# A change to a kernel

A Trainium2 kernel in raw Bass. Each change is traced through the code before it is run; then its result is given, and at the end why.

## The inputs

From the reference program:

~~~python
kernel_name = 'mk_metaformer_d4_conv_nchw96_r4_1760fa'
~~~

The reference program's inputs, by name, type and shape:

~~~text
x: float32 [16, 24, 56, 56]
L0_conv_w_qkv: float32 [24, 288]
L0_conv_pos_emb: float32 [169, 3]
L0_conv_w_out: float32 [96, 24]
L0_conv_b_out: float32 [24]
L0_ffn_W1: float32 [96, 24]
L0_ffn_b1: float32 [96]
L0_ffn_W2: float32 [24, 96]
L0_ffn_b2: float32 [24]
L1_conv_in_proj_w: float32 [96, 24]
L1_conv_conv2d_w: float32 [48, 1, 3, 3]
L1_conv_m_in_proj_w: float32 [96, 48]
L1_conv_m_conv1d_w: float32 [48, 1, 3]
L1_conv_m_conv1d_b: float32 [48]
L1_conv_m_x_proj_w: float32 [35, 48]
L1_conv_m_dt_proj_w: float32 [48, 3]
L1_conv_m_dt_proj_b: float32 [48]
L1_conv_m_A_log: float32 [48, 16]
L1_conv_m_D: float32 [48]
L1_conv_m_out_proj_w: float32 [48, 48]
L1_conv_out_proj_w: float32 [24, 48]
L1_ffn_W1: float32 [96, 24]
L1_ffn_b1: float32 [96]
L1_ffn_W2: float32 [24, 96]
L1_ffn_b2: float32 [24]
L2_conv_xw: float32 [64, 24]
L2_conv_xb: float32 [64]
L2_conv_bcw: float32 [128, 24]
L2_conv_bcb: float32 [128]
L2_conv_dw: float32 [64, 24]
L2_conv_db: float32 [64]
L2_conv_yw: float32 [64, 64]
L2_conv_yb: float32 [64]
L2_conv_mw: float32 [64, 256]
L2_conv_mb: float32 [64]
L2_conv_gw: float32 [64, 256]
L2_conv_gb: float32 [64]
L2_conv_ow: float32 [24, 64]
L2_conv_ob: float32 [24]
L2_ffn_W1: float32 [96, 24]
L2_ffn_b1: float32 [96]
L2_ffn_W2: float32 [24, 96]
L2_ffn_b2: float32 [24]
L3_conv_W_is: float32 [96, 24, 1, 3]
L3_conv_b_is: float32 [96]
L3_conv_W_ss: float32 [96, 24, 3]
L3_conv_b_ss: float32 [96]
L3_ffn_W1: float32 [96, 24]
L3_ffn_b1: float32 [96]
L3_ffn_W2: float32 [24, 96]
L3_ffn_b2: float32 [24]
~~~

## The kernel

This version passes the check below. Parts that the changes do not touch are left out, as marked.

~~~python
from contextlib import ExitStack
import numpy as np
import concourse.bass as bass
from concourse import mybir
F32 = mybir.dt.float32
BF16 = mybir.dt.bfloat16
F16 = mybir.dt.float16
E5M2 = mybir.dt.float8e5
U8 = mybir.dt.uint8
ALU = mybir.AluOpType
ACT = mybir.ActivationFunctionType
AX = mybir.AxisListType
P = 128
IMAGES = 16
C = 24
SIDE = 56
PIXELS = SIDE * SIDE
G = 4
J = IMAGES // G
ROWS = 7
N = ROWS * SIDE
K = PIXELS // N
CHUNKS = J * K
PAD = SIDE + 2
PADDED = PAD * PAD + 4
NP_ = ROWS * PAD
HID = 4 * C
BANK = 512
# ... lines 29 to 37 left out
    def sbuf(self, name, shape, dt=F32):
        return self.ctx.enter_context(self.nc.sbuf_tensor(f"{self.tag}_{name}", shape, dt))
    def psum(self, name, shape, dt=F32):
        return self.ctx.enter_context(self.nc.psum_tensor(f"{self.tag}_{name}", shape, dt))
    def sem(self, name):
        handle = self.ctx.enter_context(self.nc.semaphore(f"{self.tag}_{name}"))
        self.numbers.append(handle.num)
        return handle
# ... lines 46 to 74 left out
        self.weights_in = buf.sem("weights_in")
        self.prepared = buf.sem("prepared")
UNROLL = 4
# ... lines 78 to 82 left out
        buf = Buffers(nc, ctx, f"f{layer + 1}")
# ... lines 84 to 99 left out
        gate = buf.sbuf("gate", [P, 4])
        gate_bf = buf.sbuf("gate_bf", [P, P], BF16)
        mixed = [buf.sbuf(f"mixed{p}", [P, N]) for p in range(UNROLL)]
# ... lines 103 to 141 left out
                def load(j, k, b):
                    c = j * K + k
                    reached(sp, ff["added"], c - UNROLL + 1 + fb)
                    for g in range(G):
                        rows = (mixed_dram[j + g * J, :, k * N:(k + 1) * N] if by_image
                                else mixed_dram[c + g * CHUNKS])
                        sp.dma_start(group_rows(mixed[b], g), rows
                                     ).then_inc(st.mixed_in[b], 16)
# ... lines 150 to 159 left out
                def store(c, j, k, p):
                    if last:
                        sp.wait_ge(ff["updated"], c + 1 + fb)
                        for g in range(G):
                            sp.dma_start(dram_rows(out_dram, j, g, k * N, N),
                                         group_rows(x, g)[:, bass.ds(c * N, N)]
                                         ).then_inc(st.stored[p], 16)
                    else:
                        sp.wait_ge(ln["normed"], c + 1 + nb)
                        for g in range(G):
                            sp.dma_start(dram_rows(normed_dram, j, g, k * NP_ + PAD, NP_),
                                         group_rows(staged[p], g).rearrange("c r q -> c (r q)")
                                         ).then_inc(st.stored[p], 16)
# ... lines 173 to 241 left out
                def slot(s, turn, u, on):
                    if on[0]:
                        quantize(s, u)
                    if on[1]:
                        rectify(s - 1, 0)
                    if on[2]:
                        round_result(s - 2)
                        add_bias(s - 2)
                    if on[1]:
                        rectify(s - 1, 1)
                        quantize_hidden(s - 1, (u - 1) % 2)
                    if not last and on[3]:
                        norm(s - lag, turn - int(u < lag), (u - lag) % UNROLL)
# ... lines 255 to 295 left out
                def slot(s, turn, u, on):
                    if on[0]:
                        inverse_deviation(ff, "ff", fb, eps_t, "quantized", s)
                    if on[1]:
                        round_hidden(s - 1, 0)
                    if not last and on[3]:
                        square(ln, "ln", nb, s - 3, u)
                    if on[1]:
                        round_hidden(s - 1, 1)
                    if has_next(s):
                        square(ff, "ff", fb, s + 1, u + 1)
                    if not last and on[3]:
                        inverse_deviation(ln, "ln", nb, eps_c, "normed", s - lag)
# ... lines 309 to 355 left out
                def slot(s, turn, u, on):
                    if on[1]:
                        hidden_units(s - 1, 0)
                        hidden_units(s - 1, 1)
                    if on[2]:
                        second_product(s - 2, u % 2)
                    if not last and on[3]:
                        subtract_mean(ln, "ln", nb, "updated", "normed", s - 3, u)
                    if has_next(s):
                        subtract_mean(ff, "ff", fb, "added", "quantized", s + 1, u + 1)
                    if not last and on[3]:
                        pe.wait_ge(ff["summed16"], (s - 1 if on[2] else CHUNKS) + fb)
                        variance(ln, "ln", nb, s - 3)
                    if has_next(s):
                        variance(ff, "ff", fb, s + 1)
                    if isinstance(s, int) and s < 2:
                        multiply_zeros(2)
# ... lines 373 to 377 left out
def first_norm_phase(nc, x, normed_dram, w):
    with ExitStack() as ctx:
        buf = Buffers(nc, ctx, "n0")
# ... lines 381 to 389 left out
        weights_in, edges, prepared = (buf.sem(n) for n in ("weights_in", "edges", "prepared"))
# ... lines 391 to 393 left out
        centred, squared, varied, logged, scaled, done = (buf.sem(n) for n in (
            "centred", "squared", "varied", "logged", "scaled", "done"))
        def columns(j):
            return slice(j * PIXELS, (j + 1) * PIXELS)
        with nc.Block() as block:
            @block.sync
            def _(sp):
# ... lines 401 to 408 left out
                rows = normed_dram.rearrange("b c n -> (b c) n").rearrange("(i r) n -> i r n", i=3)
# ... lines 410 to 472 left out
            def _(pe):
                pe.wait_ge(weights_in, 2 * 16)
# ... lines 475 to 493 left out
def program(nc, w, out):
    with ExitStack() as ctx:
        buf = Buffers(nc, ctx, "all")
        x = buf.sbuf("x", [P, J * PIXELS])
        normed = nc.dram_tensor("normed", [IMAGES, C, PADDED], F32, kind="Internal").ap()
        mixed = nc.dram_tensor("mixed", [IMAGES * K, C, N], F32, kind="Internal").ap()
# ... lines 500 to 503 left out
        by_image = nc.dram_tensor("by_image", [IMAGES, C, PIXELS], F32, kind="Internal").ap()
        for layer in range(LAYERS):
            whole = layer == 1
            mixers[layer](nc, w, x, normed, by_image if whole else mixed)
            feed_forward_phase(nc, x, by_image if whole else mixed, normed, out_rows, w, st, layer,
                               whole)
HEADS = 3
HEAD_DIM = 32
WIN = 7
T = WIN * WIN
TP = 64
# ... lines 515 to 524 stand in the diff
        wo = buf.sbuf("wo", [HEAD_DIM, HEADS, C])
        b_out = buf.sbuf("b_out", [C, 1])
# ... lines 527 to 534 stand in the diff
        top = [buf.sbuf(f"top{p}", [P, 2, 6]) for p in range(2)]
        prob = [buf.sbuf(f"prob{p}", [P, PAIRS * HEADS, TP]) for p in range(2)]
# ... lines 537 to 550 stand in the diff
        gated = buf.sem("gated")
        loaded = [buf.sem(f"loaded{p}") for p in range(2)]
        left = [buf.sem(f"left{p}") for p in range(2)]
        windowed, keyed, keys_sb, valued, vals_sb, scored, topped, shifted, exped, summed, \
            shared, normal, turned, pt_sb, pt2_sb, mixed_up, resulted = (
                buf.sem(n) for n in (
                    "windowed", "keyed", "keys_sb", "valued", "vals_sb", "scored", "topped",
# ... lines 558 to 567 left out
        with nc.Block() as block:
            @block.sync
            def _(sp):
                for tile, name in ((wq, "att_wq"), (wk, "att_wk"), (wv, "att_wv"), (wo, "att_wo"),
                                   (b_out, "att_b"), (ident, "ident")):
                    sp.dma_start(tile[:], w[name]).then_inc(weights_in, 16)
                sp.wait_ge(set_up, 4)
                for p in range(2):
                    sp.dma_start(xw[p][32:32 + T], w["att_onehot"]).then_inc(weights_in, 16)
                    sp.dma_start(keys[p][32:32 + T], w["att_bias"]).then_inc(weights_in, 16)
                with sp.Fori(0, IMAGES) as b:
# ... lines 579 to 588 stand in the diff
            @block.gpsimd
            def _(pool):
# ... lines 591 to 606 stand in the diff
                    pool.tensor_tensor(prob[p][:, :, 0:T], prob[p][:, :, 0:T],
                                       share[p][:].unsqueeze(2).to_broadcast(
                                           [P, PAIRS * HEADS, T]), ALU.mult).then_inc(normal, 1)
                windows(0, 0, 0)
                windows(1, 1, 0)
                with pool.Fori(0, chunks // 2 - 1) as t:
# ... lines 613 to 618 left out
            @block.tensor
            def _(pe):
                pe.wait_ge(weights_in, 10 * 16)
# ... lines 622 to 629 stand in the diff
                    reached(pe, keys_sb, c)
                    pe.matmul(ps_keys[0:96, 0:N], mkeys[:, 0:96], xw[p][:, :, 0:T], start=True,
                              stop=True).then_inc(keyed, 1)
# ... lines 633 to 642 stand in the diff
                    pe.wait_ge(keys_sb, c + 1)
                    reached(pe, shifted, c)
                    for win in range(WINS):
                        q, half = win // 2, win % 2
                        mm = pe.matmul(ps_scores[64 * half:64 * half + TP, q // 2,
                                                 (q % 2) * HT:(q % 2 + 1) * HT],
                                       xw[p][:, win, :], keys[p][:, win, :], start=True, stop=True)
                    mm.then_inc(scored, 1)
                def turn_probabilities(c, p):
                    pe.wait_ge(normal, c + 1)
                    reached(pe, pt_sb, c)
                    reached(pe, pt2_sb, c)
# ... lines 655 to 661 stand in the diff
                    pe.wait_ge(pt2_sb, c + 1)
# ... lines 663 to 674 stand in the diff
                        keys_product(s, p)
                        values_product(s, p)
                    if on[2]:
                        weigh_values(s - 2, p)
                    if on[0]:
                        scores(s, p)
                    if on[1]:
                        turn_probabilities(s - 1, 1 - p)
                pe.wait_ge(set_up, 9)
                slots(pe, slot)
            @block.scalar
            def _(act):
                act.wait_ge(set_up, 9)
# ... lines 688 to 695 left out
                def take_values(c, p):
                    act.wait_ge(valued, c + 1)
                    reached(act, mixed_up, c - 1)
                    act.activation(vals[p][:].rearrange("t w c -> t (w c)"),
                                   ps_vals[:, 0:WINS * 2 * C], ACT.Copy).then_inc(vals_sb, 1)
# ... lines 701 to 704 left out
                def take_turned(c, p):
                    act.wait_ge(turned, c + 1)
                    reached(act, mixed_up, c - 1)
                    act.activation(pt[p][:], ps_t[:], ACT.Copy).then_inc(pt_sb, 1)
                def store(c, p):
                    act.wait_ge(resulted, c + 1)
                    act.dma_start(mixed[c], result[p][:].rearrange("c r q -> c (r q)")
                                  ).then_inc(left[p], 16)
                def slot(s, p, turn, on):
                    if on[0]:
                        take_keys(s, p)
                        take_values(s, p)
                    if on[1]:
                        take_turned(s - 1, 1 - p)
                    if on[2]:
                        store(s - 2, p)
                    if on[0]:
                        exponentials(s, p)
                slots(act, slot)
            @block.vector
            def _(dve):
                for p in range(2):
                    dve.memset(xw[p][:], 0.0).then_inc(set_up, 1)
                    dve.memset(keys[p][:], 0.0).then_inc(set_up, 1)
                for p in range(2):
                    dve.memset(pt2[p][:], 0.0)
                    dve.memset(prob[p][:], 0.0).then_inc(set_up, 1)
                dve.memset(nvals[:], 0.0).then_inc(set_up, 1)
                dve.memset(gate[:], 0.0)
                dve.memset(mkeys[:], 0.0).then_inc(set_up, 1)
                dve.wait_ge(folded, 1)
                dve.wait_ge(set_up, 8)
                dve.tensor_scalar(
# ... lines 738 to 746 stand in the diff
                    dve.tensor_reduce(top[p][:], s, AX.X, ALU.max).then_inc(topped, 1)
                    dve.wait_ge(topped, c + 1)
                    reached(dve, turned, c - 1)
                    dve.tensor_tensor(
                        prob[p][:, :, 0:T].rearrange("i (b g) j -> i b g j", b=2), s,
                        top[p][:].unsqueeze(3).to_broadcast([P, 2, 6, T]), ALU.subtract
                    ).then_inc(shifted, 1)
# ... lines 754 to 760 stand in the diff
                                      ).then_inc(summed, 1)
                    dve.wait_ge(summed, c + 1)
                    dve.reciprocal(share[p][:], total[p][:]).then_inc(shared, 1)
# ... lines 764 to 773 stand in the diff
                        sums(s - 1, 1 - p)
                    if on[2]:
                        finish(s - 2, p, turn - 1)
                    if on[0]:
                        subtract_maximum(s, p)
                    if on[1]:
                        take_turned(s - 1, 1 - p)
                slots(dve, slot)
D = 2 * C
STATES = 16
DT_RANK = 3
SMALL = 2.0 ** -6
HALF = 64
# ... lines 787 to 790 left out
DB = D // 8
# ... lines 792 to 801 left out
def mamba_phase(nc, w, x, normed, mixed):
    with ExitStack() as ctx:
        buf = Buffers(nc, ctx, "mam")
# ... lines 805 to 819 left out
        ident = buf.sbuf("ident", [P, P])
# ... lines 821 to 861 left out
        (win_in, weights_in, folded, logged0, exp_a, prep, prepared) = (buf.sem(n) for n in (
            "win_in", "weights_in", "folded", "logged0", "exp_a", "prep", "prepared"))
# ... lines 864 to 869 left out
        left = [buf.sem(f"left{p}") for p in range(2)]
# ... lines 871 to 885 left out
        weighed, carried, clipped, sers, summed, gated = (buf.sem(n) for n in (
# ... lines 887 to 900 left out
        def done(i):
            return min(max(i, 0), ITEMS)
        def columns(stage):
            return slice(stage * MT, stage * MT + MT)
        def tap_rows(first, count, s, image):
            at = (8 * s + first // 3) * PAD + first % 3
# ... lines 907 to 916 left out
        with nc.Block() as block:
# ... lines 918 to 1316 left out
            def _(dve):
# ... lines 1318 to 1368 left out
                def scan(t, i):
                    p, pair = divmod(t, 8)
                    n = 2 * t + i
                    at = p % DB * STATES + 2 * pair + i
# ... lines 1373 to 1433 left out
                for q in range(DUOS):
                    dve.wait_ge(last_mixed, q + 1)
                    reached(dve, last_finished, q - 1)
                    dve.tensor_tensor(yi_last[q % 2][:], (ps_a, ps_b)[q % 2][:, 0:MT],
                                      g_last[q][:], ALU.mult).then_inc(last_gated, 1)
            @block.gpsimd
            def _(pool):
# ... lines 1441 to 1461 left out
                def series(m):
# ... lines 1463 to 1466 left out
                    pool.tensor_tensor(es[:], quad[:], es[:], ALU.mult).then_inc(sers, 1)
                def add_positive(m):
                    pool.wait_ge(sers, m + 1)
                    pool.tensor_tensor(es[:], es[:], rv[:], ALU.add).then_inc(summed, 1)
                def step_size(m):
# ... lines 1472 to 1474 left out
                    pool.tensor_tensor(dt[:], ln1[:], es[:], ALU.add).then_inc(dts, 1)
                def times_gate(r):
                    pool.wait_ge(yi_copied, r + 1)
                    pool.wait_ge(yg_in[r % 2], 48 * (r // 2 + 1))
                    pool.tensor_tensor(yi[:], yi[:], gt[r % 2][:], ALU.mult).then_inc(gated, 1)
# ... lines 1480 to 1498 left out
LAT = 64
DIRS = 4
BY_ROW, FORWARD = (0, 2), (0, 1)
ORDER = (0, 2, 1, 3)
def four_scan_phase(nc, w, x, normed, mixed):
    with ExitStack() as ctx:
        buf = Buffers(nc, ctx, "scan")
# ... lines 1506 to 1512 stand in the diff
        w_out = buf.sbuf("w_out", [P, LAT])
        b_out = buf.sbuf("b_out", [LAT, 1])
        small = buf.sbuf("small", [P, 16])
        xin = [buf.sbuf(f"xin{p}", [P, ROWS, PAD]) for p in range(2)]
# ... lines 1517 to 1520 left out
        cs = buf.sbuf("cs", [P, 2 * PIXELS])
        by_column = {name: buf.sbuf(f"{name}_by_column", [P, 2 * PIXELS])
# ... lines 1523 to 1529 stand in the diff
        ps_in = [buf.psum(f"ps_in{i}", [P, BANK]) for i in range(4)]
        ps_merged = [buf.psum(f"ps_merged{image}", [P, BANK]) for image in range(2)]
# ... lines 1532 to 1538 stand in the diff
             "sigmoided", "gated", "outed", "resulted"))
        U, DELTA, B_, C_ = range(4)
        counters = ((projected, 4), (sided, 4), (multiplied, 1), (fronted, 1), (turned, 1),
# ... lines 1542 to 1547 stand in the diff
                for k in range(K):
                    slot(f, b, half, k, k % 2, b is not None and not (first and k == 0))
            stage(0, None, 0)
            stage(1, 0, 1)
            if pairs > 2:
                with eng.Fori(0, pairs // 2 - 1) as i:
                    stage(i * 2 + 2, i * 2 + 1, 0)
                    stage(i * 2 + 3, i * 2 + 2, 1)
            stage(None, pairs - 1, 0)
            tail(pairs * K - 1, 1)
        IMAGE_0, IMAGE_1 = slice(0, LAT), slice(LAT, P)
        def ring(tile, half):
            return tile[:, half * PIXELS:(half + 1) * PIXELS]
        def in_order(tile, half, d, k):
            image = ring(tile, half)
            at = k if d in FORWARD else K - 1 - k
# ... lines 1564 to 1566 left out
        def scan_order(name, half, d, k):
            at = k if d in FORWARD else K - 1 - k
            tile = {"decay": decay, "drive": drive}[name] if d in BY_ROW else by_column[name]
            return ring(tile, half)[:, at * N:(at + 1) * N]
        def turned_rows(name, half, k):
            return ring(by_column[name], half).rearrange("p (x y) -> p y x", y=SIDE)[
                :, k * ROWS:(k + 1) * ROWS, :]
        with nc.Block() as block:
            @block.sync
            def _(sp):
                for tile, name in ((w_in, "ss_w_in"), (yw, "ss_yw"),
# ... lines 1578 to 1601 stand in the diff
            def _(pe):
# ... lines 1603 to 1609 stand in the diff
                            mm = pe.matmul(ps_in[1 + a][rows, 0:1], merge_t[:, a, d, :], yb[:],
                                           start=(d == 0), stop=(d == DIRS - 1))
                mm.then_inc(folded, 1)
                pe.wait_ge(prepared, 2)
                def tail(c, p):
                    pe.wait_ge(gated, done(c))
                    pe.wait_ge(resulted, c)
                    pe.matmul(ps_out[0:LAT, 0:N], w_out[:], prod[:], start=True, stop=True
                              ).then_inc(outed, 1)
                def slot(f, b, half, k, p, has_tail):
                    if f is not None:
                        c = f * K + k
                        pe.wait_ge(loaded[p], f * (K * 16) + (k // 2 * 32 + 32))
                        for i, read, count in (
                                (DELTA, sided, done(c - 1, 4) - 1), (U, multiplied, done(c - 1)),
                                (C_, sided, done(c - 1, 4)), (B_, fronted, done(c - 1))):
                            pe.wait_ge(read, count)
                            pe.matmul(ps_in[i][:, 0:N], w_in[:, i, :], xin[p][:, :, 1:SIDE + 1],
                                      start=True, stop=True).then_inc(projected, 1)
                    if b is None:
                        return
                    c = b * K + k
                    if has_tail:
                        tail(c - 1, 1 - p)
                    pe.wait_ge(gated, done(c - 1))
# ... lines 1635 to 1641 stand in the diff
            @block.scalar
            def _(act):
                act.wait_ge(weights_in, 11 * 16)
                act.wait_ge(prepared, 2)
                def open_gate(c, p):
# ... lines 1647 to 1664 stand in the diff
                def turn(c, half, k):
                    act.wait_ge(fronted, done(c))
                    act.activation(turned_rows("drive", half, k),
                                   ring(drive, half)[:, k * N:(k + 1) * N].rearrange(
                                       "p (y x) -> p y x", x=SIDE), ACT.Copy).then_inc(turned, 1)
                def slot(f, b, half, k, p, has_tail):
# ... lines 1671 to 1676 left out
                    if f is not None:
                        c = f * K + k
                        at = slice(k * N, (k + 1) * N)
                        if not isinstance(f, int) or f > 1:
                            act.wait_ge(weighed, done((f - 1) * K - 1, DIRS))
                        act.wait_ge(multiplied, done(c - 1))
                        act.wait_ge(projected, done(c - 1, 4) + 1)
# ... lines 1684 to 1690 left out
                        act.wait_ge(projected, done(c - 1, 4) + 3)
                        act.activation(ring(cs, half)[:, at], ps_in[C_][:, 0:N], ACT.Copy
                                       ).then_inc(sided, 1)
                    if has_tail:
                        store(b * K + k - 1, 1 - p)
                stages(act, slot, tail)
            @block.vector
# ... lines 1698 to 1707 stand in the diff
                dve.wait_ge(prepared, 1)
                for rows, other in ((IMAGE_0, IMAGE_1), (IMAGE_1, IMAGE_0)):
                    both = ps_in[0][rows, :].rearrange("i (a d o) -> i a d o", a=2, d=DIRS)
                    dve.tensor_copy(w_merge[rows, :, rows], both[:, 0])
                    dve.tensor_copy(w_merge[rows, :, other], both[:, 1])
                dve.tensor_tensor(merge_b[:, 0:1], merge_b[:, 0:1], ps_in[1][:, 0:1], ALU.add)
# ... lines 1714 to 1728 stand in the diff
                    out, before = h[p][:, n, :], zero[:]
                    if d not in FORWARD:
# ... lines 1731 to 1736 left out
                def share(f, k, p):
                    c = f * K + k
                    dve.wait_ge(sided, done(c - 1, 4) + 3)
                    dve.wait_ge(projected, done(c - 1, 4) + 2)
                    dve.tensor_tensor(ub[:], ps_in[U][:, 0:N], rest[:], ALU.mult
                                      ).then_inc(multiplied, 1)
                def drive_with(f, half, k, p):
                    c = f * K + k
                    dve.wait_ge(multiplied, done(c))
                    dve.wait_ge(projected, done(c, 4))
# ... lines 1747 to 1749 left out
                def slot(f, b, half, k, p, has_tail):
                    if b is not None:
                        c = b * K + k
                        dve.wait_ge(fronted, done(b * K + (K - 1)))
                        dve.wait_ge(scanned, done(c - 1, DIRS))
                        dve.wait_ge(weighed, done(c - 2, DIRS))
                        for n in range(3):
                            if n == 2:
                                dve.wait_ge(turned, done(b * K + (K - 1)))
                            scan(c, 1 - half, k, p, n)
                    if has_tail:
                        tail(b * K + k - 1, 1 - p)
                    if f is not None:
                        share(f, k, p)
                    if b is not None:
                        scan(c, 1 - half, k, p, 3)
                    if f is not None:
                        drive_with(f, half, k, p)
                stages(dve, slot, tail)
            @block.gpsimd
            def _(pool):
                def slot(f, b, half, k, p, has_tail):
# ... lines 1772 to 1782 stand in the diff
                            hd = hd.rearrange("p (x y) -> p x y", y=SIDE)
                            out = out.rearrange("p (x y) -> p x y", y=SIDE)
                        pool.tensor_tensor(out, hd, in_order(cs, 1 - half, d, k), ALU.mult
                                           ).then_inc(weighed, 1)
                stages(pool, slot, lambda c, p: None)
GATES = 4
PAIRED = GATES // 2
HALF_LANES = P // 2
LOADED = ((0, 10), (10, 30), (30, PAD))
def row_lstm_phase(nc, w, x, normed, mixed):
    with ExitStack() as ctx:
        buf = Buffers(nc, ctx, "lstm")
# ... lines 1795 to 1797 left out
        bias = buf.sbuf("bias", [P, 2])
# ... lines 1799 to 1804 left out
        opened = [buf.sbuf(f"opened{p}", [P, 2, J, SIDE]) for p in range(2)]
# ... lines 1806 to 1809 left out
        ps = [buf.psum(f"ps{p}", [P, PAIRED, 2, BANK]) for p in range(2)]
        x_weights_in, h_weights_in, biases_in, prepared, zeroed, stored, stored_last = (
            buf.sem(n) for n in ("x_weights_in", "h_weights_in", "biases_in", "prepared",
                                 "zeroed", "stored",
                                 "stored_last"))
        rows_in = [buf.sem(f"rows_in{part}") for part in range(len(LOADED))]
# ... lines 1816 to 1818 left out
        W = J * SIDE
        FORGET_INPUT, NEW_OUTPUT = 0, 1
        NEW, OUTPUT = 0, 1
# ... lines 1822 to 1828 left out
        def load_rows(eng, part):
            first, end = LOADED[part]
            at = slice(first * PAD, end * PAD)
            for g in range(G):
# ... lines 1833 to 1838 left out
                ).then_inc(rows_in[part], 16)
            last = IMAGES - 1
            lane = 32 * (G - 1)
            eng.dma_start(xs[lane:lane + C, J - 1, first:end, :].rearrange("c y q -> c (y q)"),
                          normed[last, :, at]).then_inc(rows_in[part], 16)
            eng.dma_start(xs[lane + C:lane + 32, J - 1, first:end, :].rearrange(
                "c y q -> c (y q)"), normed[0, 0:32 - C, at]).then_inc(rows_in[part], 16)
# ... lines 1846 to 1851 left out
        with nc.Block() as block:
# ... lines 1853 to 1875 left out
            def _(pe):
# ... lines 1877 to 1890 left out
                def row(y, p):
                    reached(pe, hidden, y)
                    for pair in range(PAIRED):
                        for tap in range(3):
                            for half, lanes in enumerate(LANES):
                                mm = pe.matmul(ps[p][:, pair, half, 0:W], w_h[lanes, tap, pair, :],
# ... lines 1897 to 1909 left out
            def _(act):
# ... lines 1911 to 1913 left out
                def row(y, p):
# ... lines 1915 to 1921 left out
                    for half, lanes in enumerate(LANES):
                        act.activation(new[p][LANES[1 - half]].rearrange("c j q -> c (j q)"),
                                       ps[p][lanes, NEW_OUTPUT, half, 0:W], ACT.Tanh,
                                       bias=bias[lanes, NEW:NEW + 1]).then_inc(tanhed, 1)
# ... lines 1926 to 1990 left out
    w.update(ff_w1=ff_w1, ff_w2=ff_w2, ff_b1=ff_b1, ff_b2=ff_b2)
# ... lines 1992 to 1995 left out
    at = np.array([[r, s] for r in range(WIN) for s in range(WIN)])
    dist = at[None] - at[:, None] + WIN - 1
    index = dist[:, :, 0] * (2 * WIN - 1) + dist[:, :, 1]
    bias = a["L0_conv_pos_emb"][index].transpose(0, 2, 1).reshape(T, 1, HT)
# ... lines 2000 to 2010 left out
    win = np.zeros((9, C, 2, P), f)
# ... lines 2012 to 2030 left out
        at = slice(HALF * i, HALF * i + D)
# ... lines 2032 to 2053 left out
    w_out, b_out = np.zeros((P, LAT), f), np.zeros((LAT, 1), f)
    for half in range(2):
        rows = slice(LAT * half, LAT * half + LAT)
# ... lines 2057 to 2075 left out
    for q, (gate, pair, shifted) in enumerate(((0, 0, 0), (1, 0, 1), (3, 1, 0), (2, 1, 1))):
# ... lines 2077 to 2107 left out
~~~

## The check

Each version is built for the chip and then run in the instruction-level simulator with its race detector on. The run must end, and the outputs must be finite and agree with the reference within bounds. A version can fail by a data race, a semaphore race, a deadlock, NaN or inf, wrong values, a read of memory that it has not written, or a refusal by the build. The simulator fills memory that was never written with NaN and refuses most reads of bytes that still belong to an earlier tile.

## Change 1, to the kernel above

~~~diff
--- before.py
+++ after.py
@@ -515,10 +515,13 @@
 WINS = SIDE // WIN
 PAIRS = WINS // 2
 HT = HEADS * T
+HALF_ROWS = P // 2
 def attention_phase(nc, w, x, normed, mixed):
     with ExitStack() as ctx:
         buf = Buffers(nc, ctx, "att")
         chunks = IMAGES * K
+        copies = (0, 96)
+        lower, upper = slice(0, HALF_ROWS), slice(HALF_ROWS, P)
         wq = buf.sbuf("wq", [HEAD_DIM, HEADS, C])
         wk = buf.sbuf("wk", [HEAD_DIM, HEADS, C])
         wv = buf.sbuf("wv", [HEAD_DIM, HEADS, C])
@@ -527,8 +530,8 @@
         ident = buf.sbuf("ident", [P, P])
         gate = buf.sbuf("gate", [P, 4])
         mkeys = buf.sbuf("mkeys", [P, P])
-        nvals = buf.sbuf("nvals", [P, 2, 2 * C])
-        rows_in = [buf.sbuf(f"rows_in{p}", [C, ROWS, PAD]) for p in range(2)]
+        nvals = buf.sbuf("nvals", [P, 2 * C])
+        rows_in = [buf.sbuf(f"rows_in{p}", [P, ROWS, PAD]) for p in range(2)]
         xw = [buf.sbuf(f"xw{p}", [P, WINS, TP]) for p in range(2)]
         keys = [buf.sbuf(f"keys{p}", [P, WINS, HT]) for p in range(2)]
         vals = [buf.sbuf(f"vals{p}", [P, WINS, 2 * C]) for p in range(2)]
@@ -537,14 +540,14 @@
         total = [buf.sbuf(f"total{p}", [P, PAIRS * HEADS]) for p in range(2)]
         share = [buf.sbuf(f"share{p}", [P, PAIRS * HEADS]) for p in range(2)]
         pt = [buf.sbuf(f"pt{p}", [P, PAIRS, P]) for p in range(2)]
-        pt2 = [buf.sbuf(f"pt2{p}", [P, PAIRS, P]) for p in range(2)]
+        pt2 = [buf.sbuf(f"pt2{p}", [P, PAIRS // 2, P]) for p in range(2)]
         result = [buf.sbuf(f"result{p}", [C, ROWS, SIDE]) for p in range(2)]
         ps_keys = buf.psum("ps_keys", [P, BANK])
         ps_vals = buf.psum("ps_vals", [P, BANK])
         ps_scores = buf.psum("ps_scores", [P, 2, BANK])
         ps_t = buf.psum("ps_t", [P, PAIRS, P])
-        ps_t2 = buf.psum("ps_t2", [P, PAIRS, P])
-        ps_out = buf.psum("ps_out", [P, BANK])
+        ps_t2 = buf.psum("ps_t2", [P, PAIRS // 2, P])
+        ps_out = buf.psum("ps_out", [P, 2, BANK])
         weights_in = buf.sem("weights_in")
         set_up = buf.sem("set_up")
         folded = buf.sem("folded")
@@ -579,10 +582,11 @@
                     with sp.Fori(0, K // 2) as t:
                         for p in range(2):
                             sp.wait_ge(windowed, b * K + t * 2)
-                            sp.dma_start(
-                                rows_in[p][:].rearrange("c r q -> c (r q)"),
-                                normed[b, :, bass.ds((t * 2 + p) * NP_ + PAD, NP_)]
-                            ).then_inc(loaded[p], 16)
+                            for at in copies:
+                                sp.dma_start(
+                                    rows_in[p][at:at + C].rearrange("c r q -> c (r q)"),
+                                    normed[b, :, bass.ds((t * 2 + p) * NP_ + PAD, NP_)]
+                                ).then_inc(loaded[p], 16)
                 sp.wait_ge(weights_in, 10 * 16)
                 for p in range(2):
                     sp.wait_ge(left[p], 16 * chunks // 2)
@@ -591,16 +595,18 @@
                 pool.wait_ge(weights_in, 10 * 16)
                 pool.wait_ge(set_up, 9)
                 def windows(c, p, turn):
-                    pool.wait_ge(loaded[p], turn * 16 + 16)
+                    pool.wait_ge(loaded[p], turn * 32 + 32)
                     reached(pool, scored, c - 1)
                     reached(pool, gated, c)
                     pool.tensor_tensor(gate[:, 2:3], gate[:, 0:1], gate[:, 1:2], ALU.add
                                        ).then_inc(gated, 1)
-                    src = rows_in[p][:, :, 1:SIDE + 1].rearrange("c r (w s) -> c w r s", w=WINS)
-                    dst = xw[p][0:C, :, 0:T].rearrange("c w (r s) -> c w r s", r=WIN)
-                    for half in range(2):
-                        o = pool.tensor_copy(dst[:, 4 * half:4 * half + 4],
-                                             src[:, 4 * half:4 * half + 4])
+                    for at in copies:
+                        src = rows_in[p][at:at + C, :, 1:SIDE + 1].rearrange(
+                            "c r (w s) -> c w r s", w=WINS)
+                        dst = xw[p][at:at + C, :, 0:T].rearrange("c w (r s) -> c w r s", r=WIN)
+                        for half in range(2):
+                            o = pool.tensor_copy(dst[:, 4 * half:4 * half + 4],
+                                                 src[:, 4 * half:4 * half + 4])
                     o.then_inc(windowed, 1)
                 def normalize(c, p):
                     pool.wait_ge(shared, c + 1)
@@ -622,8 +628,9 @@
                 for h in range(HEADS):
                     pe.matmul(ps_keys[0:C, 32 * h:32 * h + C], wk[:, h, :], wq[:, h, :],
                               start=True, stop=True)
-                    mm = pe.matmul(ps_vals[0:C, C * h:C * h + C], wv[:, h, :], wo[:, h, :],
-                                   start=True, stop=True)
+                    for at in copies:
+                        mm = pe.matmul(ps_vals[at:at + C, C * h:C * h + C], wv[:, h, :],
+                                       wo[:, h, :], start=True, stop=True)
                 mm.then_inc(folded, 1)
                 def keys_product(c, p):
                     pe.wait_ge(windowed, c + 1)
@@ -633,10 +640,10 @@
                 def values_product(c, p):
                     reached(pe, vals_sb, c)
                     for win in range(WINS):
-                        for half in range(2):
+                        for half, at in enumerate(copies):
                             mm = pe.matmul(ps_vals[64 * half:64 * half + TP,
                                                    win * 2 * C:(win + 1) * 2 * C],
-                                           xw[p][:, win, :], nvals[:, half, :],
+                                           xw[p][at:at + 32, win, :], nvals[at:at + 32, :],
                                            start=True, stop=True)
                     mm.then_inc(valued, 1)
                 def scores(c, p):
@@ -655,7 +662,12 @@
                     for q in range(PAIRS):
                         pe.transpose(ps_t[:, q, :], prob[p][:, 3 * q:3 * q + 2, :].rearrange(
                             "i h j -> i (h j)"), ident[:])
-                        mm = pe.transpose(ps_t2[0:TP, q, :], prob[p][:, 3 * q + 2, :], ident[:])
+                        rows = (lower, upper)[q // 2]
+                        if q < PAIRS // 2:
+                            pe.transpose(ps_t2[rows, q % 2, :], prob[p][:, 3 * q + 2, :], ident[:])
+                        else:
+                            mm = pe.matmul(ps_t2[rows, q % 2, :], prob[p][:, 3 * q + 2, :],
+                                           ident[:], start=True, stop=True)
                     mm.then_inc(turned, 1)
                 def weigh_values(c, p):
                     pe.wait_ge(pt_sb, c + 1)
@@ -663,12 +675,17 @@
                     reached(pe, resulted, c)
                     for win in range(WINS):
                         q, half = win // 2, win % 2
-                        cols = slice(win * T, (win + 1) * T)
-                        pe.matmul(ps_out[0:C, cols], vals[p][:, win, 0:C],
+                        cols = slice(win % 4 * T, win % 4 * T + T)
+                        pe.matmul(ps_out[0:C, q // 2, cols], vals[p][:, win, 0:C],
                                   pt[p][:, q, 64 * half:64 * half + T], start=True, stop=False)
-                        mm = pe.matmul(ps_out[0:C, cols], vals[p][:, win, C:2 * C],
-                                       pt2[p][:, q, 64 * half:64 * half + T], start=False,
-                                       stop=True)
+                    for first in range(WINS // 2):
+                        for bank, rows in enumerate((lower, upper)):
+                            win = first + 4 * bank
+                            q, half = win // 2, win % 2
+                            cols = slice(first * T, first * T + T)
+                            mm = pe.matmul(ps_out[0:C, bank, cols], vals[p][rows, win, C:2 * C],
+                                           pt2[p][rows, q % 2, 64 * half:64 * half + T],
+                                           start=False, stop=True)
                     mm.then_inc(mixed_up, 1)
                 def slot(s, p, turn, on):
                     if on[0]:
@@ -738,9 +755,12 @@
                     mkeys[0:C, 0:96].rearrange("c (h k) -> c h k", h=HEADS)[:, :, 0:C],
                     ps_keys[0:C, 0:96].rearrange("c (h k) -> c h k", h=HEADS)[:, :, 0:C],
                     float(HEAD_DIM) ** -0.5, None, ALU.mult)
-                dve.tensor_copy(nvals[0:C, 0, 0:C], ps_vals[0:C, 0:C])
-                dve.tensor_copy(nvals[0:C, 0, C:2 * C], ps_vals[0:C, 2 * C:3 * C])
-                dve.tensor_copy(nvals[0:C, 1, 0:C], ps_vals[0:C, C:2 * C]).then_inc(set_up, 1)
+                for half, at in enumerate(copies):
+                    dve.tensor_copy(nvals[at:at + C, 0:C],
+                                    ps_vals[at:at + C, C * half:C * half + C])
+                    made = dve.tensor_copy(nvals[at:at + C, C:2 * C],
+                                           ps_vals[at:at + C, 2 * C:3 * C])
+                made.then_inc(set_up, 1)
                 def subtract_maximum(c, p):
                     dve.wait_ge(scored, c + 1)
                     s = ps_scores[:, :, 0:2 * HT].rearrange("i b (g j) -> i b g j", j=T)
@@ -754,7 +774,7 @@
                 def take_turned(c, p):
                     dve.wait_ge(turned, c + 1)
                     reached(dve, mixed_up, c - 1)
-                    dve.tensor_copy(pt2[p][0:TP], ps_t2[0:TP]).then_inc(pt2_sb, 1)
+                    dve.tensor_copy(pt2[p][:], ps_t2[:]).then_inc(pt2_sb, 1)
                 def sums(c, p):
                     dve.wait_ge(exped, c + 1)
                     dve.tensor_reduce(total[p][:], prob[p][:, :, 0:T], AX.X, ALU.add
@@ -764,10 +784,14 @@
                 def finish(c, p, n_left):
                     dve.wait_ge(mixed_up, c + 1)
                     reached(dve, left[p], n_left * 16)
-                    dve.tensor_scalar(
-                        result[p][:].rearrange("c r (w s) -> c w r s", w=WINS),
-                        ps_out[0:C, 0:N].rearrange("c (w r s) -> c w r s", w=WINS, r=WIN),
-                        b_out[:, 0:1], None, ALU.add).then_inc(resulted, 1)
+                    for bank in range(2):
+                        o = dve.tensor_scalar(
+                            result[p][:].rearrange("c r (w s) -> c w r s", w=WINS)[
+                                :, 4 * bank:4 * bank + 4],
+                            ps_out[0:C, bank, 0:4 * T].rearrange("c (w r s) -> c w r s", w=4,
+                                                                 r=WIN),
+                            b_out[:, 0:1], None, ALU.add)
+                    o.then_inc(resulted, 1)
                 dve.wait_ge(weights_in, 10 * 16)
                 def slot(s, p, turn, on):
                     if on[1]:
@@ -1506,7 +1530,6 @@
         pairs = IMAGES // 2
         w_in = buf.sbuf("w_in", [P, 4, P])
         yw = buf.sbuf("yw", [LAT, LAT])
-        merge_t = buf.sbuf("merge_t", [LAT, 2, DIRS, LAT])
         yb = buf.sbuf("yb", [LAT, 1])
         merge_b = buf.sbuf("merge_b", [P, 2])
         w_merge = buf.sbuf("w_merge", [P, DIRS, P])
@@ -1523,7 +1546,11 @@
                      for name in ("decay", "drive")}
         h = [buf.sbuf(f"h{p}", [P, DIRS, N]) for p in range(2)]
         zero = buf.sbuf("zero", [P, 1])
-        ch = buf.sbuf("ch", [P, DIRS, N])
+        product_b = buf.sbuf("product_b", [P, 1])
+        merge_t = h[0][0:LAT].rearrange("m d n -> m (d n)")[:, 0:2 * DIRS * LAT].rearrange(
+            "m (a d o) -> m a d o", a=2, d=DIRS)
+        ch_first = [buf.sbuf(f"ch_first{p}", [P, N]) for p in range(2)]
+        ch = buf.sbuf("ch", [P, DIRS - 1, N])
         gate = buf.sbuf("gate", [P, N])
         prod = buf.sbuf("prod", [P, N])
         result = buf.sbuf("result", [LAT, N])
@@ -1532,7 +1559,7 @@
         ps_out = buf.psum("ps_out", [P, BANK])
         weights_in, prepared, folded = (buf.sem(n) for n in ("weights_in", "prepared", "folded"))
         loaded = [buf.sem(f"loaded{p}") for p in range(2)]
-        left = buf.sem("left")
+        left, opened = buf.sem("left"), buf.sem("opened")
         (projected, sided, multiplied, fronted, turned, scanned, weighed, merged, sigmoided, gated,
          outed, resulted) = (buf.sem(n) for n in (
              "projected", "sided", "multiplied", "fronted", "turned", "scanned", "weighed", "merged",
@@ -1542,6 +1569,8 @@
                     (scanned, DIRS), (weighed, DIRS), (merged, 1), (gated, 1), (outed, 1))
         def done(c, per_chunk=1):
             return (c + 3) * per_chunk
+        def products(n, p):
+            return ch_first[p] if n == 0 else ch[:, n - 1, :]
         def stages(eng, slot, tail):
             def stage(f, b, half):
                 first = b is not None and isinstance(b, int) and b == 0
@@ -1578,24 +1607,35 @@
                                    (merge_t, "ss_merge_t"), (yb, "ss_yb"),
                                    (merge_b, "ss_merge_b"), (w_out, "ss_w_out"),
                                    (b_out, "ss_b_out")):
-                    sp.dma_start(tile[:], w[name]).then_inc(weights_in, 16)
+                    sp.dma_start(tile if name == "ss_merge_t" else tile[:], w[name]
+                                 ).then_inc(weights_in, 16)
                 sp.wait_ge(prepared, 1)
                 for p in range(2):
                     for image in range(2):
                         row = 32 * image + C
                         sp.dma_start(xin[p][row:row + 1], w["ss_ones"]
                                      ).then_inc(weights_in, 16)
-                with sp.Fori(0, pairs) as i:
-                    with sp.Fori(0, K // 2) as t:
-                        for p in range(2):
-                            sp.wait_ge(projected, done(i * K + (t * 2 + p) - 2, 4))
-                            for image in range(2):
-                                sp.dma_start(
-                                    xin[p][32 * image:32 * image + C].rearrange(
-                                        "c r q -> c (r q)"),
-                                    normed[i + image * pairs, :,
-                                           bass.ds((t * 2 + p) * NP_ + PAD, NP_)]
-                                ).then_inc(loaded[p], 16)
+                def load(f, k):
+                    p = k % 2
+                    sp.wait_ge(projected, done(f * K + k - 2, 4))
+                    for image in range(2):
+                        sp.dma_start(
+                            xin[p][32 * image:32 * image + C].rearrange("c r q -> c (r q)"),
+                            normed[f + image * pairs, :, k * NP_ + PAD:k * NP_ + PAD + NP_]
+                        ).then_inc(loaded[p], 16)
+                def store(c, p):
+                    sp.wait_ge(resulted, c + 1)
+                    for image in range(2):
+                        sp.dma_start(mixed[c + image * (pairs * K)],
+                                     result[32 * image:32 * image + C]).then_inc(left, 16)
+                def slot(f, b, half, k, p, has_tail):
+                    if f is not None and k == 0:
+                        load(f, 0)
+                    if f is not None and k + 1 < K:
+                        load(f, k + 1)
+                    if has_tail:
+                        store(b * K + k - 1, 1 - p)
+                stages(sp, slot, store)
                 sp.wait_ge(weights_in, 11 * 16)
                 sp.wait_ge(left, 2 * 16 * pairs * K)
             @block.tensor
@@ -1603,7 +1643,7 @@
                 pe.wait_ge(weights_in, 11 * 16)
                 for half in range(2):
                     rows = slice(64 * half, 64 * half + LAT)
-                    pe.matmul(ps_in[0][rows, :], yw[:], merge_t[:].rearrange(
+                    pe.matmul(ps_in[0][rows, :], yw[:], merge_t.rearrange(
                         "m a d o -> m (a d o)"), start=True, stop=True)
                     for a in range(2):
                         for d in range(DIRS):
@@ -1635,7 +1675,7 @@
                     for n in range(DIRS):
                         pe.wait_ge(weighed, done(c - 1, DIRS) + (n + 1))
                         for rows, ps in zip((IMAGE_0, IMAGE_1), ps_merged):
-                            mm = pe.matmul(ps[:, 0:N], w_merge[rows, n, :], ch[rows, n, :],
+                            mm = pe.matmul(ps[:, 0:N], w_merge[rows, n, :], products(n, p)[rows, :],
                                            start=(n == 0), stop=(n == DIRS - 1))
                     mm.then_inc(merged, 1)
                 stages(pe, slot, tail)
@@ -1647,18 +1687,18 @@
                     act.wait_ge(merged, done(c))
                     act.wait_ge(gated, done(c - 1))
                     act.activation(gate[IMAGE_0], ps_merged[0][IMAGE_1, 0:N], ACT.Sigmoid,
-                                   bias=merge_b[IMAGE_1, 1:2])
+                                   bias=merge_b[IMAGE_1, 1:2]).then_inc(opened, 1)
                     act.activation(gate[IMAGE_1], ps_merged[1][IMAGE_0, 0:N], ACT.Sigmoid,
-                                   bias=merge_b[IMAGE_0, 1:2]).then_inc(sigmoided, 1)
+                                   bias=merge_b[IMAGE_0, 1:2])
+                    act.wait_ge(opened, c + 1)
+                    act.activation(ps_merged[0][IMAGE_1, 0:N], ps_merged[1][IMAGE_1, 0:N],
+                                   ACT.Identity, bias=merge_b[IMAGE_1, 0:1]
+                                   ).then_inc(sigmoided, 1)
                 def store(c, p):
                     act.wait_ge(outed, done(c))
                     reached(act, left, c * 32)
                     act.activation(result[:], ps_out[0:LAT, 0:N], ACT.Identity,
                                    bias=b_out[:, 0:1]).then_inc(resulted, 1)
-                    act.wait_ge(resulted, c + 1)
-                    for image in range(2):
-                        act.dma_start(mixed[c + image * (pairs * K)],
-                                      result[32 * image:32 * image + C]).then_inc(left, 16)
                 def tail(c, p):
                     open_gate(c, p)
                     store(c, p)
@@ -1698,10 +1738,9 @@
             def _(dve):
                 dve.memset(xin[0][:], 0.0)
                 dve.memset(xin[1][:], 0.0)
-                dve.memset(h[0][:], 0.0)
-                dve.memset(h[1][:], 0.0)
                 for i, (sem, per_chunk) in enumerate(counters):
                     dve.memset(small[:, i:i + 1], 0.0).then_inc(sem, 2 * per_chunk)
+                dve.memset(product_b[:], 0.0)
                 dve.memset(zero[:], 0.0).then_inc(prepared, 1)
                 dve.wait_ge(weights_in, 11 * 16)
                 dve.wait_ge(folded, 1)
@@ -1714,15 +1753,13 @@
                 dve.tensor_tensor(merge_b[:, 1:2], merge_b[:, 1:2], ps_in[2][:, 0:1], ALU.add
                                   ).then_inc(prepared, 1)
                 dve.wait_ge(prepared, 2)
+                dve.tensor_copy(product_b[IMAGE_0], merge_b[IMAGE_0, 0:1]).then_inc(prepared, 1)
+                dve.wait_ge(prepared, 3)
                 def tail(c, p):
                     dve.wait_ge(sigmoided, c + 1)
                     dve.wait_ge(outed, done(c - 1))
-                    dve.scalar_tensor_tensor(prod[IMAGE_0], ps_merged[0][IMAGE_0, 0:N],
-                                             merge_b[IMAGE_0, 0:1], gate[IMAGE_0], ALU.add,
-                                             ALU.mult)
-                    dve.scalar_tensor_tensor(prod[IMAGE_1], ps_merged[1][IMAGE_1, 0:N],
-                                             merge_b[IMAGE_1, 0:1], gate[IMAGE_1], ALU.add,
-                                             ALU.mult).then_inc(gated, 1)
+                    dve.scalar_tensor_tensor(prod[:], ps_merged[0][:, 0:N], product_b[:, 0:1],
+                                             gate[:], ALU.add, ALU.mult).then_inc(gated, 1)
                 def scan(c, half, k, p, n):
                     d = ORDER[n]
                     a, v = scan_order("decay", half, d, k), scan_order("drive", half, d, k)
@@ -1772,11 +1809,13 @@
                     if b is None:
                         return
                     c = b * K + k
-                    pool.wait_ge(merged, done(c - 1))
+                    pool.wait_ge(merged, done(c - 2))
                     pool.wait_ge(sided, done(b * K + (K - 1), 4))
                     for n, d in enumerate(ORDER):
                         pool.wait_ge(scanned, done(c - 1, DIRS) + (n + 1))
-                        hd, out = h[p][:, n, :], ch[:, n, :]
+                        if n == 1:
+                            pool.wait_ge(merged, done(c - 1))
+                        hd, out = h[p][:, n, :], products(n, p)[:, :]
                         if d not in FORWARD:
                             out = out[:, ::-1]
                         if d not in BY_ROW:
~~~

### Trace

1. Hunks in order.
- 515: `copies = (0, 96)`, `lower`, `upper`.
- 527: `nvals` becomes [P, 48], `rows_in` [P, 7, 58].
- 537: `pt2`, `ps_t2` become [P, 2, P]; `ps_out` takes two banks.
- 579, 591: two loads per chunk on `loaded[p]`, wait 32 per turn; four pool copies into `xw` rows 0:24 and 96:120.
- 622: fold matmuls also write `ps_vals[96:120]`.
- 633: `values_product` contracts 32 rows at 0 and at 96.
- 655: `ps_t2` filled by two transposes and two identity matmuls.
- 663: `weigh_values` split into eight `start=True` matmuls, then eight `start=False`.
- 738, 754, 764: `nvals` copies, full `pt2` copy, `finish` per bank.
- 1506 to 1542: `merge_t` aliases `h[0]`; `product_b`, `ch_first`, `opened`, `products`.
- 1578: loads and stores of the scan move into `stages(sp, ...)`.
- 1603, 1635: operand renames.
- 1647: third activation writes `ps_merged[0][IMAGE_1]`.
- 1698, 1714: `h` memsets removed; one full-width `tail`.
- 1772: pool waits on `merged` relaxed for n = 0.

2. Attention space and loads. PSUM banks: `ps_keys` 1, `ps_vals` 1, `ps_scores` 2, `ps_t` 2048 B 1, `ps_t2` 1024 B at most 1, `ps_out` 2: at most 8, which fits. Each chunk adds 32 to `loaded[p]`. The next load on p waits `windowed >= b*K + t*2`; for c = 2 that is 2, so chunk 0 has been windowed before more increments reach `loaded[0]`. `xw[96:120]` lies above the one-hot rows 32:81, and the matching rows of `mkeys` and `keys` were memset to zero, so full-height products gain only zeros there, provided `take_keys` (left out) stops at row 96.

3. Fold and `nvals`. `ps_vals[96:120]` starts at partition 96, a column tile position the Trainium skill's TensorE page lists among 0/32/64/96. The vector copies run after `folded >= 1`, write rows 0:24 with heads 0 and 2 and rows 96:120 with heads 1 and 2; rows 24:32 and 120:128 hold the memset zeros. Values are as needed.

4. `values_product`: do two row tiles meet in one bank? For each win the pair is `xw[0:32]` into `ps_vals[0:64]` and `xw[96:128]` into `ps_vals[64:128]`, back to back with no wait. These are row tiles 0 and 96 in one bank, but on quadrants 0-1 and 2-3. The Trainium skill's PSUM page quotes the vendor guide that different row tiles may not access one bank at once, yet its measured collision is for one bank × quadrant. Disjoint quadrants make this a possible bank conflict, not a certain one.

5. `ps_t2`: q = 0, 1 transpose into rows 0:64, columns q; q = 2, 3 multiply `prob[:, 3q+2, :]` (128 × 64) by `ident` into rows 64:128. Each is a single matmul, nothing accumulates, all 128 × 2 × 128 elements are written before the full copy. `mm` is the q = 3 matmul, the last issued, and matmuls complete in order. Closed.

6. `weigh_values`: do the head-2 matmuls still accumulate? First loop, win 0..3: bank 0, partitions 0:24, columns 0:49, 49:98, 98:147, 147:196, each `start=True, stop=False`; win 4..7 do the same in bank 1. The PSUM page states that a first matmul clears the written bits of the whole 2 KiB bank on its quadrant, and a later non-first matmul overwrites where the bit is clear. After win 3 only columns 147:196 of bank 0 have bits set; after win 7 the same in bank 1. Second loop: `first` = 0, 1, 2 write columns 0:147 with `start=False` and find bits clear, so they overwrite heads 0 and 1 with head 2 alone; only `first` = 3 adds. The old code closed each group before the next `start=True`. Six of eight windows lose two heads in every chunk from c = 0, on every schedule. The values stay finite. By these bits the error reaches `result`, `mixed` and the output, unless the simulator objects to the overlapping open groups.

7. Row tiles in that second loop: `lower` goes to bank 0, `upper` to bank 1, so the two concurrent tiles use separate banks. The step from the full-height win 7 matmul to a half-height tile in bank 1 has one matmul between; the Trainium skill does not say more on a mode change. `finish` reads columns 0:196 of each bank after `mixed_up`, all written.

8. Scan, `merge_t` in `h[0][0:64]`, columns 0:512 of 1568. The DMA is counted in the 11 × 16; the PE reads end at `folded`; the vector engine waits `folded >= 1` before any scan writes `h`. With the memsets gone, scan writes `h[p][:, n, :]` before pool reads it under `scanned`; the choice of `before` (lines 1731 to 1736) is left out.

9. Scan SP order. Counters start at 2 per unit, so `done(c)` means chunk c finished. Stage 0: load(0,0) waits `projected >= 4`, load(0,1) 8, both preset; load(0,2) waits 12, chunk 0. PE waits `loaded[p] >= f*128 + k//2*32 + 32`: four loads of 32 per f per p give 128. In stage 1, slot k: load(1,k+1) needs chunk 8+k-1 projected, issued in PE slot k-1; store(k-1) needs `resulted >= k`, from the PE tail in slot k, after a projection whose load was issued in slot k-1. Act's `left >= c*32` depends on store c-1 of the previous slot. At k = 0 of stage 2, load(2,1) needs chunk 15, finished a stage earlier. The final `tail(63, 1)` stores the last chunk; `left` reaches 2048. No cycle.

10. `open_gate`. The third activation overwrites `ps_merged[0][IMAGE_1]` after `opened >= c + 1`, the completion of the read of those bytes. The vector `tail` waits `sigmoided`, raised by the third activation, later on a FIFO engine than both gate writes. PE rewrites `ps_merged` for chunk c only after `gated >= done(c-1)`, with `start=(n == 0)`. `product_b` is zeroed under `prepared` 1, copied under 3; the upper half carries its bias from the activation. Correct.

11. `ch_first[p]` for chunk c was last read in chunk c-2: `merged >= done(c-2)` covers it; `ch` waits `done(c-1)` at n = 1. SBUF grows by about 1.5 KiB net less the 2 KiB `merge_t`.

12. Weighing. Step 6 is certain and gives finite wrong values, two heads missing in three quarters of the windows. Step 4 is only possible, though met earlier if the detector works per whole bank. Whether the builder or simulator objects to overlapping open groups is not shown. The forecast is a completed run with wrong values.

Verdict before the run: it gives wrong values (chance of passing: 5 in 100).

### Result

The version failed with a data race.

~~~text
RaceCondition: Serialization hazard (Pool instruction with Q7 core 6 reading SBUF partitions 96-111 then Pool instruction with Q7 core 0 reading SBUF partitions 96-111): the earlier instruction is Pool instruction #8 and engine Pool is only synchronized with Pool instructions through #6 when the current instruction issues; two Q7 cores both reading, or both writing, the same 16 SBUF partitions at the same time can corrupt data and hang the Pool engine (seen on trn2 hardware). Make the Pool engine wait for the earlier instruction's completion before it issues the current one.
Earlier instruction:
I-849 :  PL TensorTensor wait:S[att_loaded0]>=32 out=[dt.float32@att_gate_set+2:[[4, 128], [1, 1]]] in=[dt.float32@att_gate_set:[[4, 128], [1, 1]], dt.float32@att_gate_set+1:[[4, 128], [1, 1]]] op=AluOpType.add  update:S[att_gated]++1
Current instruction:
I-852 :  PL TensorCopy out=[dt.float32@att_xw0_set+49152:[[512, 24], [64, 4], [1, 49]]] in=[dt.float32@att_rows_in0_set+38977:[[406, 24], [7, 4], [58, 7], [1, 7]]] 
~~~

## Trying a fix

Pool cores count from an operand's start partition. In `windows(0, 0, 0)` the 128-partition `gate` add, I-849 (#8), gives partitions 96-111 to core 6. I-852 copies `rows_in[p][96:120]` (38977 = 96 × 406 + 1), so core 0 reads them. Only synchronization through #6 exists. The new `for at in copies` pass sets this off. A wait on `gated` must precede the copies. The reverse order needs cover too: the offset copies precede later full-height `gate` adds or, with likely interleaving, `normalize`, which can also precede copies. Waits after those producers cover every order without guessing the left-out loop. Separately, step 6 found that repeated `start=True` clears bits; only the first matmul per `ps_out` bank may carry it.

~~~diff
--- before.py
+++ after.py
@@ -601,4 +601,5 @@
                     pool.tensor_tensor(gate[:, 2:3], gate[:, 0:1], gate[:, 1:2], ALU.add
                                        ).then_inc(gated, 1)
+                    pool.wait_ge(gated, c + 1)
                     for at in copies:
                         src = rows_in[p][at:at + C, :, 1:SIDE + 1].rearrange(
@@ -609,4 +610,5 @@
                                                  src[:, 4 * half:4 * half + 4])
                     o.then_inc(windowed, 1)
+                    pool.wait_ge(windowed, c + 1)
                 def normalize(c, p):
                     pool.wait_ge(shared, c + 1)
@@ -614,4 +616,5 @@
                                        share[p][:].unsqueeze(2).to_broadcast(
                                            [P, PAIRS * HEADS, T]), ALU.mult).then_inc(normal, 1)
+                    pool.wait_ge(normal, c + 1)
                 windows(0, 0, 0)
                 windows(1, 1, 0)
@@ -678,5 +681,6 @@
                         cols = slice(win % 4 * T, win % 4 * T + T)
                         pe.matmul(ps_out[0:C, q // 2, cols], vals[p][:, win, 0:C],
-                                  pt[p][:, q, 64 * half:64 * half + T], start=True, stop=False)
+                                  pt[p][:, q, 64 * half:64 * half + T],
+                                  start=(win % 4 == 0), stop=False)
                     for first in range(WINS // 2):
                         for bank, rows in enumerate((lower, upper)):
~~~

Each changed core assignment now follows a completed Pool instruction, and each new wait counts an increment issued just before it, so no cycle arises. The first matmul per output bank clears the bits; the next three overwrite clear columns, and all head-2 products add. The main remaining risk is step 4: row tiles 0 and 96 share `ps_vals`, though on different quadrants. Left-out lines and the rearranged scan phase leave a smaller risk. Chance of passing: 72 in 100.

The patched version stopped with an error in the simulator.

~~~text
RuntimeError: I-1045: start=False matmul into att_ps_out outside an open accumulation group in that PSUM bank (none started, already stopped, or the data belongs to another group): missing start=True?
~~~

### A second try, on top of the first

The `Pool` hazard no longer shows, so its cause was right; the accumulation patch fell short. I-1045 is a `start=False` matmul into `att_ps_out` with no usable open group. The message does not say which matmul it is. With one `start=True` per bank, `first` = 1, after `first` = 0 had issued `stop=True`, fits it. Restoring every start in the batched loop would bring back step 6's cleared bits. One repair is to have each window's pair opened and closed before its bank starts another. Per `first`, issue the two full-height products, one per bank, then their lower and upper head-2 products. That is the old group discipline and keeps the paired half-height products this change wants.

~~~diff
--- before.py
+++ after.py
@@ -677,11 +677,11 @@
                     pe.wait_ge(pt2_sb, c + 1)
                     reached(pe, resulted, c)
-                    for win in range(WINS):
-                        q, half = win // 2, win % 2
-                        cols = slice(win % 4 * T, win % 4 * T + T)
-                        pe.matmul(ps_out[0:C, q // 2, cols], vals[p][:, win, 0:C],
-                                  pt[p][:, q, 64 * half:64 * half + T],
-                                  start=(win % 4 == 0), stop=False)
                     for first in range(WINS // 2):
+                        for win in (first, first + 4):
+                            q, half = win // 2, win % 2
+                            cols = slice(first * T, first * T + T)
+                            pe.matmul(ps_out[0:C, q // 2, cols], vals[p][:, win, 0:C],
+                                      pt[p][:, q, 64 * half:64 * half + T], start=True,
+                                      stop=False)
                         for bank, rows in enumerate((lower, upper)):
                             win = first + 4 * bank
~~~

At most one group is open per output bank, and its closing product writes exactly the columns its opening product set. A later start clears bits but leaves finished sums. The last matmul still signals `mixed_up`, and all 196 columns per bank are written. Full-height and half-height products now alternate more often in each bank, though lower and upper tiles never share one. That ordering and the scan phase, perhaps not yet reached, are the remaining risks. Chance of passing: 77 in 100.

The patched version passed the check.

The run confirms the patched program in the simulator; it was not run on a chip. The waits cure the Pool hazard. The one on `normal` may be more than needed, since the awaited `gate` add precedes the offset copies; no run tested it alone. The first try's "only the first matmul per `ps_out` bank may carry it" is false: every full-height product now has `start=True`. The paired half-height products stay.

## Why change 1 failed

The rule comes from the message: two Q7 cores may not both read, or both write, the same 16 SBUF partitions at once, which can corrupt data and hang the Pool engine, as seen on trn2 hardware. The Trainium skill's GPSIMD Engine Reference states that consecutive Pool instructions are no barrier between cores. Before the change the window copies started at partition 0, as the `gate` add does, so each core kept its own partitions.

The second fault is in `weigh_values`. By the skill's PSUM page, a group's first matmul clears the written bits of its whole bank on the quadrants it writes, so a group still unfinished there loses its sum. The simulator further refuses, for matmuls issued as in this kernel, a `start=False` matmul outside an open accumulation group in its bank. That check stopped the first try: by the same page, a single `start=True` per bank with disjoint columns would have summed rightly. Both rules are met when each window's opening product is followed by its closing product before the next `start=True` in that bank.

The trace in hindsight. Step 1 recorded "four pool copies into `xw` rows 0:24 and 96:120", but of these copies step 2 checked only `loaded[p]`, that rows 96:120 lie above the one-hot rows, and that the matching `mkeys` and `keys` rows are zero. No step visited the Pool neighbours of the new copies. The skill's warning that Pool instructions do not order the cores warranted a race suspicion, met in chunk 0 before any `weigh_values`; the read-with-read rule appears in the message. Step 12's forecast of a completed run was false, and so was the verdict that this run would give wrong values.

Step 6's arithmetic follows the PSUM page (six of eight windows overwritten), but its batched starts were never run to a result: the first run stopped at the race, and the second stopped at I-1045 with the starts already altered. The patched version, which closes each window's group first, passed. Step 4's `values_product` is unchanged in the patched version and drew no report from the simulator, which settles nothing about the chip.

Step 11's waits and figures hold, and together its figures mean that the scan phase's SBUF shrinks: `ch` loses one slice, `ch_first` adds two, and `product_b` adds 4 bytes, a growth of 1568 + 4 bytes per partition, while `merge_t` frees 2048, a net shrink of 476.

To carry over. When a change adds a Pool instruction, check the Pool instructions before and after it that touch the same partitions from another start partition, so that a different core serves them. Where both read or both write these partitions, there must be between the two a wait or an explicit drain that shows the earlier one complete, even when both only read and touch different tensors. When it splits an accumulation over two loops, check that each group in a bank is closed before another `start=True` matmul writes that bank on the same quadrants.
